# A change to a kernel

A Trainium2 kernel in Tile. Each change is traced through the code before it is run; then its result is given, and at the end why.

## The inputs

From the reference program:

~~~python
kernel_name = 'mk_perceiver_d1_seqx_r2_a373e8'
~~~

The reference program's inputs, by name, type and shape:

~~~text
x: float32 [8, 64, 512]
ctx_1024: float32 [8, 1601, 512]
mask_BxS2_if0: int32 [8, 1601]
L0_xattn_Wk: float32 [512, 512]
L0_xattn_bk: float32 [512]
L0_xattn_Wv: float32 [512, 512]
L0_xattn_bv: float32 [512]
L0_xattn_Wq: float32 [512, 512]
L0_xattn_bq: float32 [512]
L0_xattn_Woff: float32 [80, 512]
L0_xattn_boff: float32 [80]
L0_xattn_Wo: float32 [512, 512]
L0_xattn_bo: float32 [512]
L0_attn_log_A: float32 [512]
L0_attn_W_B: float32 [512, 512]
L0_attn_b_B: float32 [512]
L0_attn_W_C: float32 [512, 512]
L0_attn_b_C: float32 [512]
L0_attn_W_D: float32 [512, 512]
L0_attn_b_D: float32 [512]
L0_attn_log_dt: float32 [1]
L0_ffn_router_weight: float32 [16, 512]
L0_ffn_router_bias: float32 [16]
L0_ffn_w_gate: float32 [16, 256, 512]
L0_ffn_w_up: float32 [16, 256, 512]
L0_ffn_w_down: float32 [16, 512, 256]
~~~

## The kernel

This version passes the check below. Parts that the changes do not touch are left out, as marked.

~~~python
import math
from contextlib import ExitStack
import ml_dtypes
import numpy as np
import concourse.bass as bass
import concourse.bacc as bacc
import concourse.tile as tile
from concourse import mybir
from concourse.bass_utils import run_bass_kernel_spmd
from concourse.masks import make_identity
from concourse._compat import with_exitstack
F32 = mybir.dt.float32
F32R = mybir.dt.float32r
BF16 = mybir.dt.bfloat16
F16 = mybir.dt.float16
I32 = mybir.dt.int32
U32 = mybir.dt.uint32
AF = mybir.ActivationFunctionType
ALU = mybir.AluOpType
AX = mybir.AxisListType
PSUM = bass.MemoryType.PSUM
P = 128
B, Q, D = 8, 64, 512
T = B * Q
H, HD, NK = 16, 32, 5
S = 1601
NC = D // P
NT = T // P
HT = T // 2
E, I = 16, 256
LO_POS, HI_POS = 96, 1569
NQ = NK * Q
BLOCKS = [3, 3, 3, 2, 2, 2] + [1] * 4 + [0] * 6
ORDER = [0, 6, 1, 7, 2, 8, 3, 9, 4, 5]
UNITS = [r for r in ORDER for _ in range(BLOCKS[r])]
NU = len(UNITS)
FEW = [10, 11, 12, 13]
CAP = 32
NM = NU + len(FEW)
NOVER = 15
MAGIC = 12582912.0
NBLK = 13
class Work:
    def __init__(self, nc):
        self.nc = nc
    def split(self, hi, lo, src, lo_eng=None, hi_eng=None):
        nc = self.nc
        if hi_eng is None:
            nc.scalar.copy(hi, src)
        else:
            hi_eng.tensor_copy(hi, src)
        return (lo_eng or nc.vector).tensor_tensor(lo, src, hi, ALU.subtract)
    def mm3(self, out, lh, rh, steps, more_follow=False):
        n = len(steps)
        for i, k in enumerate(steps):
            lhi, llo = lh(k)
            rhi, rlo = rh(k)
            last = i == n - 1 and not more_follow
            self.nc.tensor.matmul(out, lhi, rlo, start=(i == 0), stop=False)
            self.nc.tensor.matmul(out, lhi, rhi, start=False, stop=False)
            self.nc.tensor.matmul(out, llo, rhi, start=False, stop=last)
def layernorms(nc, pool, xs, outs, tag, centred=None):
    V = nc.vector
    n = len(xs)
    mv = pool.tile([P, n, 2], F32, name=f"bmv{tag}", tag=f"bmv{n}")
    for i, x in enumerate(xs):
        st = pool.tile([P, 6], F32, name=f"bst{tag}{i}", tag="bst")
        V.bn_stats(st, x)
        V.bn_aggr(mv[:, i], st)
    if centred:
        for i, x in enumerate(xs):
            V.tensor_scalar(outs[i], x, mv[:, i, 0:1], None, ALU.subtract)
            centred(i, outs[i])
    ve = pool.tile([P, n], F32, name=f"ve{tag}", tag=f"ve{n}")
    V.tensor_scalar(ve, mv[:, :, 1], 1e-5, None, ALU.add)
    xh = pool.tile([P, n], F32, name=f"xh{tag}", tag=f"xh{n}")
    V.tensor_scalar(xh, ve, -0.5, None, ALU.mult)
    sh = pool.tile([P, n], I32, name=f"sh{tag}", tag=f"sh{n}")
    V.tensor_scalar(sh, ve.bitcast(I32), 1, None, ALU.arith_shift_right)
    y = pool.tile([P, n], F32, name=f"y{tag}", tag=f"y{n}")
    V.tensor_scalar(y.bitcast(I32), sh, -1.0, 1597463007.0, ALU.mult, ALU.add)
    t = pool.tile([P, n], F32, name=f"t{tag}", tag=f"t{n}")
    for _ in range(3):
        if n == 1:
            V.scalar_tensor_tensor(t, y, y, xh, ALU.mult, ALU.mult)
        else:
            V.tensor_tensor(t, y, y, ALU.mult)
            V.tensor_tensor(t, t, xh, ALU.mult)
        V.scalar_tensor_tensor(y, t, 1.5, y, ALU.add, ALU.mult)
    if not centred:
        for i, x in enumerate(xs):
            V.tensor_scalar(outs[i], x, mv[:, i, 0:1], y[:, i:i + 1], ALU.subtract, ALU.mult)
    return y
@with_exitstack
def tile_perceiver(ctx: ExitStack, tc: tile.TileContext, a, out, dbg=None):
    nc = tc.nc
    wk = Work(nc)
    dbg = dbg or {}
    V = nc.vector
    const = ctx.enter_context(tc.tile_pool(name="const", bufs=1))
    ident = const.tile([P, P], F32, name="ident")
    make_identity(nc, ident)
    x1 = const.tile([P, NT, D], F32, name="x1")
    xv = a["x"].rearrange("(t p) d -> p t d", p=P)
    cones = const.tile([P, 120], F32, name="cones")
    V.memset(cones, 1.0)
    farflag = const.tile([1, 1], I32, name="farflag")
    small = ctx.enter_context(tc.tile_pool(name="small", bufs=4))
    dram = ctx.enter_context(tc.tile_pool(name="dram", bufs=1, space=bass.MemoryType.DRAM))
    xn2d = dram.tile([T, D], F32, name="xn2d")
    ixd = dram.tile([NT, 80, P], F32, name="ixd")
    pools = {}
    def psum(stack, w, n):
        if w:
            pools["w"] = stack.enter_context(tc.tile_pool(name="psW", bufs=w, space=PSUM))
        pools["n"] = stack.enter_context(tc.tile_pool(name="psN", bufs=n, space=PSUM))
    def wide(nm):
        return pools["w"].tile([P, 1024], F32, name=nm, tag="w")
    def narrow(nm):
        return pools["n"].tile([P, 512], F32, name=nm, tag="n")
    def after(first, second):
        tc.add_manual_dep(second.ins, first.ins.name, mybir.DependencyInfo(
            mybir.DependencyClass.NoSync, mybir.DependencyReason.DATA), reason="order")
    def transposed(xn, hi, lo, tt, nm):
        ps = narrow(f"tr{nm}")
        for c in range(NC):
            nc.tensor.transpose(ps[:, c * P:(c + 1) * P], xn[:, c * P:(c + 1) * P], ident)
        v = ps.rearrange("p (c t) -> p c t", c=NC)
        wk.split(hi[:, :, tt * P:(tt + 1) * P], lo[:, :, tt * P:(tt + 1) * P], v)
    def route_constants():
        c = {}
        for nm, sh, dtp in (("rbR", [P, E], F32), ("c_iota", [P, P], F32), ("c_tri", [P, 2, P], BF16),
                            ("c_jlt", [P, 4, 4], F32), ("c_ndg", [P, 4, 4], F32), ("c_tok", [P, NT], F32),
                            ("c_idx", [P, P], F16), ("c_shift", [CAP, 4, P], BF16), ("c_few", [E, P], BF16),
                            ("c_rev", [1, E], BF16), ("c_c16", [P, P], BF16), ("c_rk", [E, 2, P], BF16),
                            ("c_ecol", [E, 1], BF16)):
            c[nm] = rt.tile(sh, dtp, name=nm)
            nc.sync.dma_start(c[nm], a[nm])
        return c
    rt = ctx.enter_context(tc.tile_pool(name="rt", bufs=1))
    pools["r"] = rt
    lg = rt.tile([P, NT, E], F32, name="lg")
    NK4 = NT * 4
    def r_(shape, nm, dtp=F32):
        return pools["r"].tile([P] + shape, dtp, name=nm, tag=nm)
    def route_half(h, rs):
        if h == 0:
            rs.update(sc=r_([NT, E], "scs"), ch=r_([NT, 4, 4], "ch"), oh=r_([NT, 4, E], "oh"),
                      msk=r_([NT, E], "msk", BF16), jblk=r_([NT, E], "jblk"), rank=r_([NT, E], "rank"),
                      posk=r_([NT, 4], "posk"), R=r_([NK4, P], "R", F16))
# ... lines 151 to 153 left out
        def f_(shape, nm, dtp=F32):
            return rt.tile([P] + shape, dtp, name=f"{nm}{h}", tag=f"{nm}{h}")
# ... lines 156 to 186 left out
        V.tensor_tensor(oh[:, n2].rearrange("p t k e -> p (t k) e"), iot[:, None, 0:E].to_broadcast(sh),
                        idf.rearrange("p t k -> p (t k)")[:, :, None].to_broadcast(sh), ALU.is_equal)
        with nc.allow_low_precision(reason="sums of four numbers 0 or 1 with at most one 1"):
            V.tensor_reduce(msk[:, n2], oh[:, n2].rearrange("p t k e -> p t e k"), axis=AX.X, op=ALU.add)
        pr = narrow(f"rank{h}")
        for t in range(2 * h, 2 * h + 2):
            o_ = pr[:, (t % 2) * E:(t % 2 + 1) * E]
            nc.tensor.matmul(o_, tri[:, 0], msk[:, t], start=True, stop=(t == 0))
            for s_ in range(t):
                nc.tensor.matmul(o_, tri[:, 1], msk[:, s_], start=False, stop=(s_ == t - 1))
        rs[f"pr{h}"] = pr
    def route_places(h, rs):
        oh, jblk, rank, posk, R = (rs[k] for k in ("oh", "jblk", "rank", "posk", "R"))
# ... lines 200 to 204 left out
        tmp = rt.tile([P, 2, 4, E], F32, name=f"tmp{h}", tag=f"tmp{h}")
# ... lines 206 to 211 left out
    def route_order(rs):
# ... lines 213 to 221 left out
        key = rt.tile([E, E + 1], F32, name="key", tag="key")
        V.tensor_copy(key, pk[:E, :E + 1])
        GT = rt.tile([E, E], BF16, name="GT", tag="GT")
# ... lines 225 to 228 left out
        OT = rt.tile([E, E], BF16, name="OT", tag="OT")
        V.tensor_scalar(OT, po[:E, :E], rs["c_tok"][:E, 0:1], -1.0, ALU.subtract, ALU.is_equal)
        OF = rt.tile([E, E], BF16, name="OF", tag="OF")
        V.scalar_tensor_tensor(OF, key[:, :E], 16.0 * (CAP + 1), OT, ALU.is_lt, ALU.mult)
        rc = rt.tile([E, 1], F32, name="rc", tag="rc")
        V.tensor_copy(rc, po[:E, E:E + 1])
        Oc = rt.tile([E, E], BF16, name="Oc", tag="Oc")
# ... lines 236 to 241 left out
        eri = rt.tile([1, E], I32, name="eri", tag="eri")
        V.tensor_copy(eri, pb[0:1, 2 * E:3 * E])
        blk = r_([E], "blk")
        V.tensor_scalar(blk, pk[:, :E], 1.0 / 2048.0, 0.49245, ALU.mult, ALU.add)
        V.tensor_scalar(blk, blk, MAGIC, -MAGIC, ALU.add, ALU.add)
        rs.update(pb=pb, eri=eri, blk=blk)
    def chosen(rs, un, n, nm):
        tmp = r_([NT, 4, E], "tmp")
        unk = r_([NK4], "unk")
        V.tensor_tensor(tmp, rs["oh"], un[:, :, None, :].to_broadcast([P, NT, 4, E]), ALU.mult)
        V.tensor_reduce(unk, tmp.rearrange("p t k e -> p (t k) e"), axis=AX.X, op=ALU.add)
        UO = r_([NK4, n], f"UO{nm}", F16)
        sh = [P, NK4, n]
        V.tensor_tensor(UO, rs["c_idx"][:, None, 1:n + 1].to_broadcast(sh), unk[:, :, None].to_broadcast(sh),
                        ALU.is_equal)
        return UO
    def slot_tokens(rs, UO, n):
        pt = narrow("slots")
        for i in range(NK4):
            nc.tensor.matmul(pt[:, :n], rs["R"][:, i], UO[:, i], start=(i == 0), stop=(i == NK4 - 1))
        return pt
    def slot_weights(rs, UO, n, nm):
        sh = [P, NK4, n]
        VW = r_([NK4, 3, n], f"VW{nm}", BF16)
        for i in range(3):
            V.tensor_tensor(VW[:, :, i], UO, rs["wp"][:, i, :, None].to_broadcast(sh), ALU.mult)
        pw = narrow(f"slotw{nm}")
        for i in range(NK4):
            nc.tensor.matmul(pw[:, :3 * n], rs["R1"][:, i], VW[:, i].rearrange("p v u -> p (v u)"),
                             start=(i == 0), stop=(i == NK4 - 1))
        s3 = r_([3, n], f"s3{nm}")
        V.tensor_copy(s3.rearrange("p v u -> p (v u)"), pw[:, :3 * n])
        return s3
    def summed(s3, sw):
        V.tensor_tensor(sw, s3[:, 0], s3[:, 1], ALU.add)
        V.tensor_tensor(sw, sw, s3[:, 2], ALU.add)
    def scatter_places(tok, sidx, emp):
        V.tensor_scalar(emp, tok, 0.5, 4096.0, ALU.is_lt, ALU.mult)
        return V.scalar_tensor_tensor(sidx, tok, -1.0, emp, ALU.add, ALU.add)
    def route_units(rs):
        pb, jblk = rs["pb"], rs["jblk"]
# ... lines 283 to 289 left out
        UO = chosen(rs, un, NM, "m")
        pt = slot_tokens(rs, UO, NM)
        gidx = r_([NU + 1], "gidx", I32)
        last = V.tensor_scalar(gidx[:, :NU], pt[:, :NU], -1.0, 0.0, ALU.add, ALU.max)
        tok = r_([NM], "tok")
        after(last, V.tensor_copy(tok, pt[:, :NM]))
        rs.update(gidx=gidx, UO=UO, tok=tok, tb=tb, last=last)
    def route_weights(rs):
        oh, sc, UO, R, tok, gidx = (rs[k] for k in ("oh", "sc", "UO", "R", "tok", "gidx"))
        sidx = r_([NU + 1], "sidx", I32)
        emp = r_([NU + 1], "emp")
        scatter_places(tok[:, :NU], sidx[:, :NU], emp[:, :NU])
        R1 = r_([NK4, P], "R1", BF16)
        after(rs["last"], V.tensor_scalar(R1, R, 1.0, None, ALU.min))
        tmp = r_([NT, 4, E], "tmpw")
        after(rs["last"], V.tensor_tensor(tmp, oh, sc[:, :, None, :].to_broadcast([P, NT, 4, E]), ALU.mult))
        wts = r_([NT, 4], "wts")
        wtf = wts.rearrange("p t k -> p (t k)")
        V.tensor_reduce(wtf, tmp.rearrange("p t k e -> p (t k) e"), axis=AX.X, op=ALU.add)
        wsum = r_([NT], "wsum")
        V.tensor_reduce(wsum, wts, axis=AX.X, op=ALU.add)
        V.tensor_scalar(wsum, wsum, 1e-20, None, ALU.add)
        V.reciprocal(wsum, wsum)
        V.tensor_tensor(wts, wts, wsum[:, :, None].to_broadcast([P, NT, 4]), ALU.mult)
        V.tensor_scalar(wts, wts, 2.5, None, ALU.mult)
        wp = r_([3, NK4], "wp", BF16)
        w1 = r_([NK4], "w1")
        V.tensor_copy(wp[:, 0], wtf)
        V.tensor_tensor(w1, wtf, wp[:, 0], ALU.subtract)
        V.tensor_copy(wp[:, 1], w1)
        V.tensor_tensor(wp[:, 2], w1, wp[:, 1], ALU.subtract)
        rs.update(wp=wp, R1=R1)
        s3 = slot_weights(rs, UO, NM, "m")
        sw = r_([NU + 1], "sw")
        summed(s3[:, :, :NU], sw[:, :NU])
        nf = len(FEW)
        few = rt.tile([CAP, 5, nf], BF16, name="few", tag="few")
        hund = rt.tile([CAP, nf], F32, name="hund", tag="hund")
        tf = tok[:CAP, NU:NM]
        V.tensor_scalar(hund, tf, 1.0 / 16.0, -0.46875, ALU.mult, ALU.add)
        V.tensor_scalar(hund, hund, MAGIC, -MAGIC, ALU.add, ALU.add)
        V.tensor_scalar(few[:, 0], hund, 16.0, None, ALU.mult)
        V.scalar_tensor_tensor(few[:, 1], hund, -16.0, tf, ALU.mult, ALU.add)
        V.tensor_copy(few[:, 2:], s3[:CAP, :, NU:NM])
        pf = narrow("few")
        for g in range(nf):
            nc.tensor.matmul(pf[:, :5], rs["c_shift"][:, g], few[:, :, g], start=(g == 0), stop=(g == nf - 1))
        f5 = r_([5], "f5")
        V.tensor_copy(f5, pf[:, :5])
        tfew = r_([1], "tfew")
        V.tensor_tensor(tfew, f5[:, 0:1], f5[:, 1:2], ALU.add)
        V.tensor_scalar(gidx[:, NU:], tfew, -1.0, 0.0, ALU.add, ALU.max)
        scatter_places(tfew, sidx[:, NU:], emp[:, NU:])
        summed(f5[:, 2:, None], sw[:, NU:])
        over = r_([E], "over")
        V.tensor_tensor(over, rs["blk"], rs["tb"][:, 0], ALU.subtract)
        V.tensor_scalar(over, over, 0.0, None, ALU.max)
        oend = r_([E], "oend")
        V.tensor_tensor_scan(oend, rs["c_tri"][:, 1, :E], over, 0.0, ALU.mult, ALU.add)
        nov = rt.tile([1, 1], I32, name="nov", tag="nov")
        V.tensor_copy(nov, oend[0:1, E - 1:E])
        rs.update(sw=sw, sidx=sidx, over=over, oend=oend, nov=nov)
    def route_beyond(rs):
        jblk, tb, over, oend, iot = (rs[k] for k in ("jblk", "tb", "over", "oend", "c_iota"))
        ob = r_([E], "ob")
        V.tensor_tensor(ob, oend, over, ALU.subtract)
        V.scalar_tensor_tensor(ob, ob, 1.0, tb[:, 0], ALU.add, ALU.subtract)
        un, inm = r_([NT, E], "un"), r_([NT, E], "inm")
        shE = [P, NT, E]
        V.tensor_tensor(inm, jblk, tb[:, 0, None, :].to_broadcast(shE), ALU.is_ge)
        V.tensor_tensor(un, jblk, ob[:, None, :].to_broadcast(shE), ALU.add)
        V.tensor_tensor(un, un, inm, ALU.mult)
        UO = chosen(rs, un, NOVER, "o")
        tok = r_([NOVER], "toko")
        V.tensor_copy(tok, slot_tokens(rs, UO, NOVER)[:, :NOVER])
        gidx, sidx, emp, sw = (r_([NOVER], f"{n}o", d) for n, d in (("gidx", I32), ("sidx", I32), ("emp", F32),
                                                                    ("sw", F32)))
        V.tensor_scalar(gidx, tok, -1.0, 0.0, ALU.add, ALU.max)
        scatter_places(tok, sidx, emp)
        summed(slot_weights(rs, UO, NOVER, "o"), sw)
        ex1 = r_([NOVER, E], "ex1")
        V.tensor_tensor(ex1, oend[:, None, :].to_broadcast([P, NOVER, E]),
                        iot[:, 0:NOVER, None].to_broadcast([P, NOVER, E]), ALU.is_le)
        exf = r_([NOVER], "exf")
        V.tensor_reduce(exf, ex1, axis=AX.X, op=ALU.add)
        exi = r_([NOVER], "exi", I32)
        V.tensor_scalar(exi, exf, 15.0, None, ALU.min)
        return gidx, sidx, sw, exi
    def layers(general, rs):
        xs = ExitStack()
        psum(xs, 3, 2)
        xp = xs.enter_context(tc.tile_pool(name="xp", bufs=1))
        w8 = xs.enter_context(tc.tile_pool(name="w8", bufs=1))
        rawp = xs.enter_context(tc.tile_pool(name="rawp", bufs=2))
        def load_split(nm, shape, pool, tag=None, lo_engs=(nc.gpsimd,)):
            raw = rawp.tile(shape, F32, name=f"{nm}r", tag="raw")
            hi = pool.tile(shape, F32R, name=f"{nm}h", tag=(tag or nm) + "h")
            lo = pool.tile(shape, F32R, name=f"{nm}l", tag=(tag or nm) + "l")
            n = shape[1] // len(lo_engs)
            for i, eng in enumerate(lo_engs):
                cs = slice(i * n, (i + 1) * n)
                nc.sync.dma_start(raw[:, cs], a[nm][:, cs])
            for i, eng in enumerate(lo_engs):
                cs = slice(i * n, (i + 1) * n)
                wk.split(hi[:, cs], lo[:, cs], raw[:, cs], lo_eng=eng)
            return hi, lo
        def load(nm, shape, pool, dtp=F32):
            t_ = pool.tile(shape, dtp, name=nm)
            nc.sync.dma_start(t_, a[nm])
            return t_
        ap_ = xs.enter_context(tc.tile_pool(name="ap", bufs=2 if general else 3))
        qT = xp.tile([P, NC, T], F32, name="qT")
        flags = xp.tile([80, 2], F32, name="flags")
        kv = {}
        al = ExitStack()
        kvp = al.enter_context(tc.tile_pool(name="kvp", bufs=2 if general else 4))
        crp = al.enter_context(tc.tile_pool(name="crp", bufs=2))
        def load_ctx(b, src=None):
            cr = crp.tile([P, NC, P], F32, name=f"cr{b}", tag="cr")
            nc.sync.dma_start(cr, a["ctxw"][b] if src is None else src)
            return cr
        def project_kv(b, src=None):
            cr = load_ctx(b, src)
            ch = crp.tile([P, NC, P], F32R, name=f"ch{b}", tag="ch")
            cl = crp.tile([P, NC, P], F32R, name=f"cl{b}", tag="cl")
            wk.split(ch, cl, cr, lo_eng=nc.gpsimd)
            kv[b] = kvp.tile([P, 2, D], F32, name=f"kv{b}", tag="kv")
            for j, (wh, wl) in enumerate((wkk, wvv)):
                ps = narrow(f"kvp{b}{j}")
                wk.mm3(ps, lambda c: (ch[:, c, :], cl[:, c, :]),
                       lambda c: (wh[:, c, :], wl[:, c, :]), range(NC))
                V.tensor_tensor(kv[b][:, j], ps, bkv[:, j], ALU.add)
        with ExitStack() as es:
            ep = es.enter_context(tc.tile_pool(name="ep", bufs=1))
            ip = es.enter_context(tc.tile_pool(name="ip", bufs=2))
# ... lines 425 to 427 left out
            for t in range(2, 4):
                nc.sync.dma_start(x1[:, t, :], xv[:, t, :])
            bq = load("bqT", [P, NC], ep)
            woff = load_split("WoffT", [P, NC, 80], ep, None, (V,))
            wkk = load_split("WkT", [P, NC, D], w8, "wa", (nc.gpsimd, nc.gpsimd))
            boff = load("boff", [80, 2], ep)
            mk = load("maskT", [P, 13, B], ep, I32)
            loc = load("c_loc", [80, Q], ep)
            wvv = load_split("WvT", [P, NC, D], w8, "wb", (nc.gpsimd, nc.gpsimd))
            npos = load("c_npos", [P, 1], xp)
            bkv = load("bkv", [P, 2, D], xp)
            Lf = ep.tile([80, B, Q], F32, name="Lf")
            Lif = ep.tile([80, B, Q], F32, name="Lif")
            def two_parts(nm):
                t_ = ap_.tile([P, 2, NC, HT], F32R, name=f"{nm}hl", tag="A")
                return t_[:, 0], t_[:, 1]
            def lengths():
                mf = ep.tile([P, 13, B], F32, name="mf")
                V.tensor_scalar(mf, mk, -1.0, 1.0, ALU.mult, ALU.add)
                ml = ep.tile([P, B], F32, name="ml")
# ... lines 448 to 450 left out
                L = ep.tile([80, B], F32, name="L")
                V.tensor_scalar(L, lps[:80, :B], -1.0, None, ALU.add)
                V.tensor_copy(Lf, L[:, :, None].to_broadcast([80, B, Q]))
                Li = ep.tile([80, B], F32, name="Li")
                V.reciprocal(Li, L)
                V.tensor_copy(Lif, Li[:, :, None].to_broadcast([80, B, Q]))
            for h in range(2):
                xnh, xnl = two_parts(f"xn{h}")
                xn = [ip.tile([P, D], F32, name=f"xn{2 * h + tt}", tag=f"xn{tt}", bufs=1) for tt in range(2)]
# ... lines 460 to 462 left out
                if h == 0:
                    lengths()
                hs = slice(h * HT, (h + 1) * HT)
                qTh, qTl = two_parts(f"qT{h}")
                for e2 in range(2):
                    ps = narrow(f"qps{h}{e2}")
                    for ee in range(2):
                        e = 2 * e2 + ee
                        wk.mm3(ps[:, ee * HT:(ee + 1) * HT],
                               lambda c: (wq[0][:, c, e * P:(e + 1) * P],
                                          wq[1][:, c, e * P:(e + 1) * P]),
                               lambda c: (xnh[:, c, :], xnl[:, c, :]), range(NC))
                        nc.scalar.activation(qT[:, e, hs], ps[:, ee * HT:(ee + 1) * HT],
                                             AF.Identity, bias=bq[:, e:e + 1])
                    wk.split(qTh[:, 2 * e2:2 * e2 + 2, :], qTl[:, 2 * e2:2 * e2 + 2, :],
                             qT[:, 2 * e2:2 * e2 + 2, hs])
                po = narrow(f"po{h}")
                wk.mm3(po[:80, :HT], lambda c: (woff[0][:, c], woff[1][:, c]),
                       lambda c: (qTh[:, c, :], qTl[:, c, :]), range(NC))
                raw = ip.tile([80, HT], F32, name=f"ix{h}", tag="ix")
                V.tensor_scalar(raw, po[:80, :HT], boff[:, 0:1], boff[:, 1:2], ALU.add, ALU.add)
# ... lines 484 to 487 left out
                u = ip.tile([80, HT], F32, name=f"u{h}", tag="u")
# ... lines 489 to 500 left out
                fl = ip.tile([80, HT], F32, name=f"fl{h}", tag="fl")
# ... lines 502 to 507 left out
        vp = al.enter_context(tc.tile_pool(name="vp", bufs=4))
        qp = al.enter_context(tc.tile_pool(name="qp", bufs=2))
        lp = al.enter_context(tc.tile_pool(name="lp", bufs=1))
        wself = rawp.tile([P, 8, P], F32, name="wself", tag="raw")
        nc.sync.dma_start(wself, a["c_wsel"])
        wsel = lp.tile([P, 8, P], F32R, name="wsel")
        nc.scalar.copy(wsel, wself)
        ssel = load("c_ssel", [P, 60], lp)
        borow = load("bo", [P, D], lp)
        wo = load_split("WoT", [P, NC, D], lp)
        def row_weights(t, q4, minus_pos):
            A = ap_.tile([P, 20, P], F32, name=f"A{t}{q4}", tag="A")
            Af = A.rearrange("p i t -> p (i t)")
            src = ixd[t, q4 * 20:(q4 + 1) * 20].rearrange("(o k) t -> o (k t)", o=1)
            nc.sync.dma_start(Af, src.to_broadcast([P, 20 * P]))
            nc.scalar.activation(Af, Af, AF.Abs, bias=minus_pos)
            V.tensor_scalar(Af, Af, -1.0, 0.0, ALU.add, ALU.min)
            return A
        def sample(t, q4, j, A):
            ps = wide(f"s{t}{q4}{j}").rearrange("p (b n) -> p b n", b=2)[:, :, :NQ]
            for bb in range(2):
                for hh in range(4):
                    col = (q4 * 4 + hh) * HD
                    nc.tensor.matmul(ps[hh * 32:(hh + 1) * 32, bb],
                                     kv[2 * t + bb][:, j, col:col + HD],
                                     A[:, hh * 5:(hh + 1) * 5, bb * Q:(bb + 1) * Q],
                                     start=True, stop=True, tile_position=(0, hh * 32))
            return ps
        def product(t, q4, pk):
            pr = qp.tile([P, 2, NQ], F32, name=f"pr{t}{q4}", tag="pr")
            qv = qT[:, q4, t * P:(t + 1) * P].rearrange("p (b q) -> p b q", b=2)
            V.tensor_tensor(pr.rearrange("p b (k q) -> p b k q", k=NK),
                            pk.rearrange("p b (k q) -> p b k q", k=NK),
                            qv[:, :, None, :].to_broadcast([P, 2, NK, Q]), ALU.mult)
            return pr
        def score(q4, prs, scp):
            for qq, pr in ((q4 - 1, prs[0]), (q4, prs[1])):
                for bb in range(2):
                    g = bb * 2 + qq % 2
                    nc.tensor.matmul(scp[g * 32:(g + 1) * 32, :NQ],
                                     ssel[:, 28 - 4 * (qq // 2):60 - 4 * (qq // 2)], pr[:, bb],
                                     start=(qq < 2), stop=(qq >= 2), tile_position=(0, g * 32))
        def softmax(t, scp):
            sv = scp[:, :NQ].rearrange("p (k q) -> p k q", k=NK)
            mn = small.tile([P, Q], F32, name=f"mn{t}", tag="mn")
            V.tensor_reduce(mn, sv.rearrange("p k q -> p q k"), axis=AX.X, op=ALU.min)
            ex = qp.tile([P, NK, Q], F32, name=f"ex{t}", tag="ex")
            V.tensor_tensor(ex, sv, mn[:, None, :].to_broadcast([P, NK, Q]), ALU.subtract)
            nc.scalar.activation(ex, ex, AF.Exp, scale=-0.5 / math.sqrt(HD))
            sm = small.tile([P, Q], F32, name=f"sm{t}", tag="sm")
            V.tensor_reduce(sm, ex.rearrange("p k q -> p q k"), axis=AX.X, op=ALU.add)
            rc = small.tile([P, Q], F32, name=f"rc{t}", tag="rc")
# ... lines 560 to 562 left out
            ah = qp.tile([P, NQ], F32R, name=f"ah{t}", tag="ah", bufs=1)
            al_ = qp.tile([P, NQ], F32R, name=f"al{t}", tag="al", bufs=1)
            wk.split(ah, al_, ex.rearrange("p k q -> p (k q)"))
            return ah, al_
        def weigh(t, q4, at, svq, cT):
            pb = wide(f"pb{t}{q4}").rearrange("p (b n) -> p b n", b=2)[:, :, :NQ]
            for bb in range(2):
                w = wsel[:, bb * 4 + q4, :]
                nc.tensor.matmul(pb[:, bb], w, at[0], start=True, stop=False)
                nc.tensor.matmul(pb[:, bb], w, at[1], start=False, stop=True)
            pm = qp.tile([P, 2, NQ], F32, name=f"pm{t}{q4}", tag="pm")
            V.tensor_tensor(pm, pb, svq, ALU.mult)
            V.tensor_reduce(cT[:, q4].rearrange("p (b q) -> p b q", b=2),
                            pm.rearrange("p b (k q) -> p b q k", k=NK), axis=AX.X, op=ALU.add)
        def new_cT(t):
            return lp.tile([P, NC, P], F32, name=f"cT{t}", tag="cT")
        def output(t, cT):
            cTh = lp.tile([P, NC, P], F32R, name=f"cTh{t}", tag="cTh")
            cTl = lp.tile([P, NC, P], F32R, name=f"cTl{t}", tag="cTl")
            wk.split(cTh, cTl, cT)
            nc.gpsimd.tensor_tensor(x1[:, t, :], x1[:, t, :], borow, ALU.add)
            po = narrow(f"wo{t}")
            wk.mm3(po, lambda c: (cTh[:, c, :], cTl[:, c, :]),
                   lambda c: (wo[0][:, c, :], wo[1][:, c, :]), range(NC))
            V.tensor_tensor(x1[:, t, :], po, x1[:, t, :], ALU.add)
        ssw = {}
        def ss_weights(i):
            if i == 0:
                ssw["b"] = load_split("WBT", [P, NC, D], w8, "wa")
            elif i == 1:
                ssw["d"] = load_split("WDT", [P, NC, D], w8, "wb")
            else:
                raw = rawp.tile([P, NC, D], F32, name="WCTr", tag="raw")
                nc.sync.dma_start(raw, a["WCT"])
                hi = ap_.tile([P, NC, D], F32R, name="WCTh", tag="A")
                lo = ap_.tile([P, NC, D], F32R, name="WCTl", tag="A")
                wk.split(hi, lo, raw)
                ssw["c"] = hi, lo
        if not general:
            steps = [(t, q4) for t in range(NT) for q4 in range(4)]
            n = len(steps)
            A = {0: row_weights(0, 0, npos), 1: row_weights(0, 1, npos)}
            svs, prs, scps, att, cTs = {}, {}, {}, {}, {}
            for i in range(n + 5):
                if i + 2 < n:
                    A[i + 2] = row_weights(*steps[i + 2], npos)
                if i < n:
# ... lines 610 to 613 left out
                    prs[i] = product(t, q4, pk)
                    pv = sample(t, q4, 1, A.pop(i))
                    svs[i] = vp.tile([P, 2, NQ], F32, name=f"svq{t}{q4}", tag="svq")
                    nc.scalar.copy(svs[i], pv)
                    if q4 % 2:
                        score(q4, (prs.pop(i - 1), prs.pop(i)), scps[t])
                    if q4 == 3:
                        att[t] = softmax(t, scps.pop(t))
                if i >= 4 and i - 4 < n:
                    t, q4 = steps[i - 4]
                    if q4 == 0:
                        cTs[t] = new_cT(t)
                    weigh(t, q4, att[t], svs.pop(i - 4), cTs[t])
                    if q4 == 3:
                        output(t, cTs.pop(t))
                if i in (1, 3, 5, 7):
                    project_kv(4 + i // 2)
                if i in (8, 10, n):
                    ss_weights({8: 0, 10: 1}.get(i, 2))
                if i == 6:
                    rs.update(route_constants())
        else:
            for t in range(NT):
                acc = lp.tile([P, 2, 4, 2, NQ], F32, name=f"acc{t}", tag="acc")
                V.memset(acc, 0.0)
                with tc.For_i(0, NBLK, 1) as i:
                    far = qp.tile([P, 1], F32, name=f"far{t}", tag="far")
# ... lines 641 to 644 left out
                    for q4 in range(4):
                        A = row_weights(t, q4, far)
# ... lines 647 to 660 left out
        if not general:
            fm = small.tile([80, 1], F32, name="flagm", tag="flagm")
# ... lines 663 to 668 left out
        sp = xs.enter_context(tc.tile_pool(name="sp", bufs=1))
        s2h = [xs.enter_context(tc.tile_pool(name=f"s2{h}", bufs=1)) for h in range(2)]
        s2t = xs.enter_context(tc.tile_pool(name="s2t", bufs=2))
        scol = load("scol", [P, 9], sp)
        m0 = load("c_m0", [P, HT], sp)
        bcd = load("bcd", [P, 2, D], sp)
        wr = load("WrT", [P, NC, E], sp)
        dt = sp.tile([P, 1], F32, name="dt")
        nc.scalar.activation(dt, scol[:, 8:9], AF.Exp)
        abar = sp.tile([P, NC], F32, name="abar")
# ... lines 679 to 681 left out
        am = sp.tile([P, NC, HT], F32, name="am")
        nc.gpsimd.tensor_tensor(am, m0[:, None, :].to_broadcast([P, NC, HT]),
                                abar[:, :, None].to_broadcast([P, NC, HT]), ALU.mult)
        bsum = sp.tile([P, D], F32, name="bsum")
# ... lines 686 to 688 left out
        def ss_in(h):
            s2 = s2h[h]
            xh = s2.tile([P, NC, HT], F32R, name=f"sxh{h}", tag="sxh")
            xl = s2.tile([P, NC, HT], F32R, name=f"sxl{h}", tag="sxl")
            xn = [s2.tile([P, D], F32, name=f"sxn{2 * h + tt}", tag=f"sxn{tt}") for tt in range(2)]
            layernorms(nc, small, [x1[:, 2 * h + tt, :] for tt in range(2)], xn, f"s{h}")
            for tt in range(2):
                t = 2 * h + tt
                transposed(xn[tt], xh, xl, tt, f"s{t}")
                nc.gpsimd.tensor_tensor(x1[:, t, :], x1[:, t, :], bsum, ALU.add)
            st[h] = (xh, xl)
        def ss_state(h):
            s2 = s2h[h]
            xh, xl = st[h]
            bu = s2.tile([P, NC, HT], F32, name=f"bu{h}", tag="bu")
            xsc = s2.tile([P, NC, HT], F32, name=f"xsc{h}", tag="xsc")
            xsh = s2.tile([P, NC, HT], F32R, name=f"xsh{h}", tag="xsh")
            xsl = s2.tile([P, NC, HT], F32R, name=f"xsl{h}", tag="xsl")
            for c2 in range(2):
                ps = narrow(f"bu{h}{c2}")
                for cc in range(2):
                    c = 2 * c2 + cc
                    cs = slice(c * P, (c + 1) * P)
                    pc = ps[:, cc * HT:(cc + 1) * HT]
                    wk.mm3(pc, lambda k: (wb[0][:, k, cs], wb[1][:, k, cs]),
                           lambda k: (xh[:, k], xl[:, k]), range(NC))
                    V.tensor_scalar(bu[:, c], pc, scol[:, 4 + c:5 + c], dt, ALU.add, ALU.mult)
                    V.tensor_tensor_scan(xsc[:, c], am[:, c], bu[:, c], 0.0, ALU.mult, ALU.add)
                cs = slice(2 * c2, 2 * c2 + 2)
                wk.split(xsh[:, cs], xsl[:, cs], xsc[:, cs])
            st[h] = (xh, xl, xsh, xsl)
        def ss_out(t):
            xh, xl, xsh, xsl = st[t // 2]
            ts = slice((t % 2) * P, (t % 2 + 1) * P)
            ps = narrow(f"y{t}")
            parts = [(xh, xl, wd, k) for k in range(NC)] + [(xsh, xsl, wc, k) for k in range(NC)]
            wk.mm3(ps, lambda i: (i[0][:, i[3], ts], i[1][:, i[3], ts]),
                   lambda i: (i[2][0][:, i[3]], i[2][1][:, i[3]]), parts)
            V.tensor_tensor(x1[:, t, :], x1[:, t, :], ps, ALU.add)
        def ff_in(t):
            s2 = s2h[t // 2]
            nc.sync.dma_start(out[t * P:(t + 1) * P, :], x1[:, t, :])
            xc = s2.tile([P, D], F32, name=f"fxc{t}", tag=f"sxn{t % 2}")
            pl = narrow(f"lg{t}")
            def logits(i, xc):
                pt = narrow(f"ftr{t}")
                for c in range(NC):
                    nc.tensor.transpose(pt[:, c * P:(c + 1) * P], xc[:, c * P:(c + 1) * P], ident)
                fT = s2t.tile([P, NC, P], F32, name=f"fT{t}", tag="fT")
                nc.scalar.copy(fT.rearrange("p c t -> p (c t)"), pt)
                for c in range(NC):
                    nc.tensor.matmul(pl[:, :E], fT[:, c], wr[:, c], start=(c == 0), stop=(c == NC - 1))
            rstd = layernorms(nc, small, [x1[:, t, :]], [xc], f"f{t}", logits)
            V.tensor_scalar(lg[:, t], pl[:, :E], rstd, None, ALU.mult)
            xn = s2t.tile([P, D], F32, name=f"fxn{t}", tag="fxn")
# ... lines 744 to 759 left out
        route_half(1, rs)
        if "x2" in dbg and not general:
            nc.sync.dma_start(dbg["x2"].rearrange("(t p) d -> p t d", p=P), x1)
        route_order(rs)
        route_places(1, rs)
        route_units(rs)
        xs.close()
    def experts(general, rs):
        ms = ExitStack()
        psum(ms, 0, 8)
        g_ = "g" if general else ""
        er2 = rt.tile([1, E], I32, name="er2", tag="er2")
        after(rs["last"], V.tensor_copy(er2, rs["eri"]))
        pools["r"] = ms.enter_context(tc.tile_pool(name="rm", bufs=1))
        route_weights(rs)
        mr = ms.enter_context(tc.tile_pool(name="mr", bufs=2))
        mg = ms.enter_context(tc.tile_pool(name="mg", bufs=2))
        md = ms.enter_context(tc.tile_pool(name="md", bufs=2))
        mx = ms.enter_context(tc.tile_pool(name="mx", bufs=3))
        mq = ms.enter_context(tc.tile_pool(name="mq", bufs=1))
        NGU = NC * D
        NW = NGU + 2 * D
        first_idx = rs["eri"][0:1, 0:1]
        class Weights:
            def __init__(self, nm, idx):
                self.nm, self.idx = f"{nm}{g_}", idx
            def source(self):
                e = nc.values_load(self.idx, engines=[mybir.EngineType.SP], min_val=0, max_val=15,
                                   skip_runtime_bounds_check_because="an expert's number")
                return a["moe"][bass.ds(e, 1)].rearrange("o p w -> p (o w)")
            def load(self):
                src = self.source()
                self.raw = []
                for p_ in range(3):
                    r = mr.tile([P, 1024], F32, name=f"mr{self.nm}{p_}", tag=f"mr{p_}")
                    nc.sync.dma_start(r, src[:, p_ * 1024:(p_ + 1) * 1024])
                    self.raw.append(r)
            def split(self, part):
                nm = self.nm
                if part == 0:
                    self.gh = mg.tile([P, NGU], F32R, name=f"gh{nm}", tag="gh")
                    self.gl = mg.tile([P, NGU], F32R, name=f"gl{nm}", tag="gl")
                    self.dh = md.tile([P, 2 * D], F32R, name=f"dh{nm}", tag="dh")
                    self.dl = md.tile([P, 2 * D], F32R, name=f"dl{nm}", tag="dl")
                if part < 2:
                    cs = slice(part * 1024, (part + 1) * 1024)
                    h, l = self.gh[:, cs], self.gl[:, cs]
                else:
                    h, l = self.dh, self.dl
                s_ = wk.split(h, l, self.raw[part])
                if self.idx is first_idx:
                    after(rs["last"], s_)
        class Whole(Weights):
            def load(self):
                src = self.source()
                self.raw = mq.tile([P, NW], F32, name=f"mq{self.nm}", tag=f"mq{self.nm}")
                for p_ in range(3):
                    cs = slice(p_ * 1024, (p_ + 1) * 1024)
                    nc.sync.dma_start(self.raw[:, cs], src[:, cs])
        class Unit:
            def __init__(self, nm, w, gidx, sidx, sw):
                self.nm, self.w, self.gidx, self.sidx, self.sw = f"{nm}{g_}", w, gidx, sidx, sw
            def gather(self):
                self.xg = mx.tile([P, D], F32, name=f"xg{self.nm}", tag="xg", bufs=5)
                nc.gpsimd.indirect_dma_start(
                    out=self.xg, out_offset=None, in_=xn2d,
                    in_offset=bass.IndirectOffsetOnAxis(ap=self.gidx, axis=0))
            def rows(self):
                self.xh = mx.tile([P, NC, P], F32R, name=f"mxh{self.nm}", tag="mxh")
                self.xl = mx.tile([P, NC, P], F32R, name=f"mxl{self.nm}", tag="mxl")
                transposed(self.xg, self.xh, self.xl, 0, f"m{self.nm}")
            def gate_up(self, half):
                w = self.w
                if half == 0:
                    self.pg = narrow(f"pg{self.nm}")
                for c in (2 * half, 2 * half + 1):
                    ws = slice(c * D, (c + 1) * D)
                    nc.tensor.matmul(self.pg, self.xh[:, c], w.gl[:, ws], start=(c == 0), stop=False)
                    nc.tensor.matmul(self.pg, self.xh[:, c], w.gh[:, ws], start=False, stop=False)
                    nc.tensor.matmul(self.pg, self.xl[:, c], w.gh[:, ws], start=False, stop=(c == NC - 1))
            def act(self):
                self.hs = mx.tile([P, I], F32, name=f"hs{self.nm}", tag="hs")
                nc.scalar.activation(self.hs, self.pg[:, :I], AF.Silu)
                V.tensor_tensor(self.hs, self.hs, self.pg[:, I:], ALU.mult)
            def turned(self):
                ph = narrow(f"ph{self.nm}")
                for c in range(2):
                    nc.tensor.transpose(ph[:, c * P:(c + 1) * P], self.hs[:, c * P:(c + 1) * P], ident)
                return ph[:, :I]
            def turn(self):
                self.hh = mx.tile([P, I], F32R, name=f"hh{self.nm}", tag="hh")
                self.hl = mx.tile([P, I], F32R, name=f"hl{self.nm}", tag="hl")
                wk.split(self.hh, self.hl, self.turned())
            def down(self):
                w = self.w
                self.py = narrow(f"py{self.nm}")
                wk.mm3(self.py, lambda c: (self.hh[:, c * P:(c + 1) * P], self.hl[:, c * P:(c + 1) * P]),
                       lambda c: (w.dh[:, c * D:(c + 1) * D], w.dl[:, c * D:(c + 1) * D]), range(2))
            def store(self):
                y = mx.tile([P, D], F32, name=f"y{self.nm}", tag="y", bufs=2)
                nc.scalar.activation(y, self.py, AF.Copy, scale=self.sw)
                nc.gpsimd.indirect_dma_start(
                    out=out, out_offset=bass.IndirectOffsetOnAxis(ap=self.sidx, axis=0),
                    in_=y, in_offset=None, compute_op=ALU.add, bounds_check=T - 1, oob_is_err=False)
        class Shared(Unit):
            def quads(self, ps, lhs, k0, kn):
                for k in kn:
                    for g in range(4):
                        gs = slice(g * CAP, (g + 1) * CAP)
                        nc.tensor.matmul(ps[gs, :], lhs[:, k - k0, gs], self.w[g].raw[:, k * D:(k + 1) * D],
                                         start=(k == k0), stop=(k == k0 + lhs.shape[1] - 1),
                                         tile_position=(0, g * CAP))
            def rows(self):
                ps = narrow(f"tr{self.nm}")
                for c in range(NC):
                    nc.tensor.transpose(ps[:, c * P:(c + 1) * P], self.xg[:, c * P:(c + 1) * P], ident)
                self.xT = mx.tile([P, NC, P], F32, name=f"mxT{self.nm}", tag="mxh")
                nc.scalar.copy(self.xT.rearrange("p c t -> p (c t)"), ps)
            def gate_up(self, half):
                if half == 0:
                    self.pg = narrow(f"pg{self.nm}")
                self.quads(self.pg, self.xT, 0, (2 * half, 2 * half + 1))
            def turn(self):
                self.hT = mx.tile([P, 2, P], F32, name=f"mhT{self.nm}", tag="hh")
                nc.scalar.copy(self.hT.rearrange("p c t -> p (c t)"), self.turned())
            def down(self):
                self.py = narrow(f"py{self.nm}")
                self.quads(self.py, self.hT, NC, (NC, NC + 1))
        def run_units(U, loads):
            n = len(U)
            ws, first = [], {}
            for i, un in enumerate(U):
                if isinstance(un.w, Weights) and un.w not in ws:
                    first[i] = len(ws)
                    ws.append(un.w)
            todo = list(ws if loads is None else loads)
            def do(i, f, *args):
                if 0 <= i < n:
                    getattr(U[i], f)(*args)
            def wdo(i, f, *args):
                if i in first:
                    getattr(ws[first[i]], f)(*args)
            def wload(k):
                while todo and (k >= len(ws) or ws[k] in todo):
                    todo.pop(0).load()
            LEAD = 1
            wload(LEAD - 1)
            for i in range(-4, n + 3):
                if i + 2 in first:
                    wload(first[i + 2] + LEAD)
                do(i + 4, "gather")
                do(i - 1, "act")
                wdo(i + 2, "split", 0)
                do(i, "gate_up", 0)
                do(i - 1, "turn")
                do(i - 2, "store")
                wdo(i + 2, "split", 1)
                do(i, "gate_up", 1)
                do(i + 1, "rows")
                wdo(i + 2, "split", 2)
                do(i - 1, "down")
        gidx, sidx, sw = rs["gidx"], rs["sidx"], rs["sw"]
        rw = {r: Weights(f"r{r}", first_idx if r == 0 else er2[0:1, r:r + 1]) for r in ORDER}
        fw = [Whole(f"f{g}", er2[0:1, r:r + 1]) for g, r in enumerate(FEW)]
        def at(u):
            return gidx[:, u:u + 1], sidx[:, u:u + 1], sw[:, u:u + 1]
        units = [Unit(u, rw[r], *at(u)) for u, r in enumerate(UNITS)]
        units.insert(NU - 1, Shared("f", fw, *at(NU)))
        loads = [rw[r] for r in ORDER]
        for g, k in enumerate((8, 7, 5, 3)):
            loads.insert(k, fw[3 - g])
        run_units(units, loads)
        def over_units(by, x0, x1_):
            gi, si, sw_, exi = by
            run_units([Unit(f"x{x}", Weights(f"x{x}", exi[0:1, x:x + 1]), gi[:, x:x + 1], si[:, x:x + 1],
                            sw_[:, x:x + 1]) for x in range(x0, x1_)], None)
        if general:
            over_units(route_beyond(rs), 0, NOVER)
        else:
            nover = nc.values_load(rs["nov"][0:1, 0:1], min_val=0, max_val=NOVER,
                                   skip_runtime_bounds_check_because="only compared")
            with tc.If(nover > 0):
                by = route_beyond(rs)
                over_units(by, 0, 3)
                with tc.If(nover > 3):
                    over_units(by, 3, 6)
                    with tc.If(nover > 6):
                        over_units(by, 6, NOVER)
        ms.close()
        pools["r"] = rt
    state = {}
    layers(False, state)
# ... lines 952 to 957 left out
def layout(x, ctx_1024, mask_BxS2_if0, **w):
# ... lines 959 to 961 left out
    def lhs(m):
        n, k = m.shape
        return np.ascontiguousarray(m.T.reshape(k // P, P, n).transpose(1, 0, 2))
    def percol(v):
        return np.ascontiguousarray(v.reshape(-1, P).T)
    d = {"x": np.ascontiguousarray(x.reshape(T, D))}
    cw = np.concatenate([ctx[:, :LO_POS], ctx[:, HI_POS:]], axis=1)
# ... lines 969 to 1017 left out
    d["c_shift"] = sf.astype(ml_dtypes.bfloat16)
    fw = np.zeros((E, P), f)
    fw[FEW] = 1.0
    d["c_few"] = fw.astype(ml_dtypes.bfloat16)
    d["c_rev"] = (E - 1 - np.arange(E, dtype=f))[None].astype(bf16)
    d["c_c16"] = np.full((P, P), 16.0, f).astype(bf16)
    first = [1 + (UNITS + FEW).index(r) if r in UNITS + FEW else 0 for r in range(E)]
    rk = np.stack([np.array(BLOCKS, f), np.array(first, f)], axis=1)
    d["c_rk"] = np.ascontiguousarray(np.broadcast_to(rk[:, :, None], (E, 2, P))).astype(bf16)
# ... lines 1027 to 1032 left out
    d["c_loc"] = np.ascontiguousarray(np.broadcast_to(np.arange(Q, dtype=f)[None], (80, Q)))
    ws = np.zeros((P, 8, P), f)
    for bb in range(2):
        for q4 in range(4):
            for h4 in range(4):
                ws[32 * (2 * bb + q4 % 2) + 4 * (q4 // 2) + h4, bb * 4 + q4, h4 * 32:(h4 + 1) * 32] = 1.0
    d["c_wsel"] = ws
    ss = np.zeros((P, 60), f)
    ss[np.arange(P), 28 + np.arange(P) // 32] = 1.0
    d["c_ssel"] = ss
    return d
def kernel(**inputs):
    arrays = layout(**inputs)
    nc = bacc.Bacc("TRN2", target_bir_lowering=False, num_devices=1)
    aps = {n: nc.dram_tensor(n, v.shape, mybir.dt.from_np(v.dtype), kind="ExternalInput").ap()
           for n, v in arrays.items()}
    out = nc.dram_tensor("out", (T, D), F32, kind="ExternalOutput").ap()
    with tile.TileContext(nc, schedule_with_timeline_sim=True) as tc:
        tile_perceiver(tc, aps, out)
    r = run_bass_kernel_spmd(nc, [arrays], core_ids=[0])
    return np.asarray(r.results[0]["out"]).reshape(B, Q, D)
~~~

## The check

Each version is built for the chip and then run in the instruction-level simulator with its race detector on. The run must end, and the outputs must be finite and agree with the reference within bounds. A version can fail by a data race, a semaphore race, a deadlock, NaN or inf, wrong values, a read of memory that it has not written, or a refusal by the build. The simulator fills memory that was never written with NaN and refuses most reads of bytes that still belong to an earlier tile. Tile gives a tile its slot at its first write; tiles of one tag take their slots in the order in which the code first writes them, while other ready work may be reordered; a deadlock over slots is found when the kernel is built.

## Change 1, to the kernel above

~~~diff
--- before.py
+++ after.py
@@ -36,6 +36,7 @@
 NU = len(UNITS)
 FEW = [10, 11, 12, 13]
 CAP = 32
+FEWAT = [4, 7, 10, 13]
 NM = NU + len(FEW)
 NOVER = 15
 MAGIC = 12582912.0
@@ -296,11 +297,11 @@
         rs.update(gidx=gidx, UO=UO, tok=tok, tb=tb, last=last)
     def route_weights(rs):
         oh, sc, UO, R, tok, gidx = (rs[k] for k in ("oh", "sc", "UO", "R", "tok", "gidx"))
-        sidx = r_([NU + 1], "sidx", I32)
+        sidx, sw = rs["sidx"], rs["sw"]
         emp = r_([NU + 1], "emp")
         scatter_places(tok[:, :NU], sidx[:, :NU], emp[:, :NU])
         R1 = r_([NK4, P], "R1", BF16)
-        after(rs["last"], V.tensor_scalar(R1, R, 1.0, None, ALU.min))
+        V.tensor_scalar(R1, R, 1.0, None, ALU.min)
         tmp = r_([NT, 4, E], "tmpw")
         after(rs["last"], V.tensor_tensor(tmp, oh, sc[:, :, None, :].to_broadcast([P, NT, 4, E]), ALU.mult))
         wts = r_([NT, 4], "wts")
@@ -320,7 +321,6 @@
         V.tensor_tensor(wp[:, 2], w1, wp[:, 1], ALU.subtract)
         rs.update(wp=wp, R1=R1)
         s3 = slot_weights(rs, UO, NM, "m")
-        sw = r_([NU + 1], "sw")
         summed(s3[:, :, :NU], sw[:, :NU])
         nf = len(FEW)
         few = rt.tile([CAP, 5, nf], BF16, name="few", tag="few")
@@ -348,7 +348,7 @@
         V.tensor_tensor_scan(oend, rs["c_tri"][:, 1, :E], over, 0.0, ALU.mult, ALU.add)
         nov = rt.tile([1, 1], I32, name="nov", tag="nov")
         V.tensor_copy(nov, oend[0:1, E - 1:E])
-        rs.update(sw=sw, sidx=sidx, over=over, oend=oend, nov=nov)
+        rs.update(over=over, oend=oend, nov=nov)
     def route_beyond(rs):
         jblk, tb, over, oend, iot = (rs[k] for k in ("jblk", "tb", "over", "oend", "c_iota"))
         ob = r_([E], "ob")
@@ -768,10 +768,10 @@
         ms = ExitStack()
         psum(ms, 0, 8)
         g_ = "g" if general else ""
+        pools["r"] = ms.enter_context(tc.tile_pool(name="rm", bufs=1))
         er2 = rt.tile([1, E], I32, name="er2", tag="er2")
-        after(rs["last"], V.tensor_copy(er2, rs["eri"]))
-        pools["r"] = ms.enter_context(tc.tile_pool(name="rm", bufs=1))
-        route_weights(rs)
+        erf = [rt.tile([1, 1], I32, name=f"erf{g}", tag=f"erf{g}") for g in range(4)]
+        rs.update(sidx=r_([NU + 1], "sidx", I32), sw=r_([NU + 1], "sw"))
         mr = ms.enter_context(tc.tile_pool(name="mr", bufs=2))
         mg = ms.enter_context(tc.tile_pool(name="mg", bufs=2))
         md = ms.enter_context(tc.tile_pool(name="md", bufs=2))
@@ -809,6 +809,8 @@
                 s_ = wk.split(h, l, self.raw[part])
                 if self.idx is first_idx:
                     after(rs["last"], s_)
+                    if part == 0:
+                        after(s_, V.tensor_copy(er2, rs["eri"]))
         class Whole(Weights):
             def load(self):
                 src = self.source()
@@ -840,7 +842,7 @@
             def act(self):
                 self.hs = mx.tile([P, I], F32, name=f"hs{self.nm}", tag="hs")
                 nc.scalar.activation(self.hs, self.pg[:, :I], AF.Silu)
-                V.tensor_tensor(self.hs, self.hs, self.pg[:, I:], ALU.mult)
+                self.hu = V.tensor_tensor(self.hs, self.hs, self.pg[:, I:], ALU.mult)
             def turned(self):
                 ph = narrow(f"ph{self.nm}")
                 for c in range(2):
@@ -885,14 +887,13 @@
             def down(self):
                 self.py = narrow(f"py{self.nm}")
                 self.quads(self.py, self.hT, NC, (NC, NC + 1))
-        def run_units(U, loads):
+        def run_units(U, hooks={}):
             n = len(U)
             ws, first = [], {}
             for i, un in enumerate(U):
                 if isinstance(un.w, Weights) and un.w not in ws:
                     first[i] = len(ws)
                     ws.append(un.w)
-            todo = list(ws if loads is None else loads)
             def do(i, f, *args):
                 if 0 <= i < n:
                     getattr(U[i], f)(*args)
@@ -900,8 +901,8 @@
                 if i in first:
                     getattr(ws[first[i]], f)(*args)
             def wload(k):
-                while todo and (k >= len(ws) or ws[k] in todo):
-                    todo.pop(0).load()
+                if k < len(ws):
+                    ws[k].load()
             LEAD = 1
             wload(LEAD - 1)
             for i in range(-4, n + 3):
@@ -909,6 +910,8 @@
                     wload(first[i + 2] + LEAD)
                 do(i + 4, "gather")
                 do(i - 1, "act")
+                if i in hooks:
+                    hooks[i](U[i - 1] if i > 0 else None)
                 wdo(i + 2, "split", 0)
                 do(i, "gate_up", 0)
                 do(i - 1, "turn")
@@ -920,19 +923,23 @@
                 do(i - 1, "down")
         gidx, sidx, sw = rs["gidx"], rs["sidx"], rs["sw"]
         rw = {r: Weights(f"r{r}", first_idx if r == 0 else er2[0:1, r:r + 1]) for r in ORDER}
-        fw = [Whole(f"f{g}", er2[0:1, r:r + 1]) for g, r in enumerate(FEW)]
+        fw = [Whole(f"f{g}", erf[g][0:1, 0:1]) for g, r in enumerate(FEW)]
         def at(u):
             return gidx[:, u:u + 1], sidx[:, u:u + 1], sw[:, u:u + 1]
         units = [Unit(u, rw[r], *at(u)) for u, r in enumerate(UNITS)]
         units.insert(NU - 1, Shared("f", fw, *at(NU)))
-        loads = [rw[r] for r in ORDER]
-        for g, k in enumerate((8, 7, 5, 3)):
-            loads.insert(k, fw[3 - g])
-        run_units(units, loads)
+        def load_few(g):
+            def f(u):
+                after(u.hu, V.tensor_copy(erf[g], rs["eri"][0:1, FEW[g]:FEW[g] + 1]))
+                fw[g].load()
+            return f
+        hooks = {i: load_few(g) for g, i in enumerate(FEWAT)}
+        hooks[0] = lambda u: route_weights(rs)
+        run_units(units, hooks)
         def over_units(by, x0, x1_):
             gi, si, sw_, exi = by
             run_units([Unit(f"x{x}", Weights(f"x{x}", exi[0:1, x:x + 1]), gi[:, x:x + 1], si[:, x:x + 1],
-                            sw_[:, x:x + 1]) for x in range(x0, x1_)], None)
+                            sw_[:, x:x + 1]) for x in range(x0, x1_)])
         if general:
             over_units(route_beyond(rs), 0, NOVER)
         else:
~~~

### Trace

1. The hunks in the diff's order.
   - `FEWAT = [4, 7, 10, 13]`: a new list of loop indices.
   - `route_weights`: `sidx` and `sw` come from `rs`, the ordering edge on `R1` goes, and the tile call for `sw` and the two `rs` entries go.
   - `experts` head: pool `rm` opens earlier. `er2` ([1,16] I32, pool `rt`, tag `er2`) loses its write here. Four [1,1] I32 tiles `erf0..erf3` are new, `sidx` and `sw` are made here, and the call to `route_weights` goes.
   - `Weights.split`: for the first expert, part 0 gains `V.tensor_copy(er2, rs["eri"])`.
   - `act`: keeps the instruction as `self.hu`.
   - `run_units`: `loads` and `todo` go, `hooks` comes, and `wload(k)` loads `ws[k]` directly.
   - `fw` takes its index from `erf[g]`. `load_few` copies and loads at i = 4, 7, 10, 13, and hook 0 runs `route_weights`.
   - `over_units`: drops the second argument.

2. The unit table. `BLOCKS` gives 3,3,3,2,2,2,1,1,1,1, so `NU` = 19, and `UNITS` = 0,0,0,6,1,1,1,7,2,2,2,8,3,3,9,4,4,5,5. The `Shared` unit is inserted at 18, so n = 20. `first` becomes {0:0, 3:1, 4:2, 7:3, 8:4, 11:5, 12:6, 14:7, 15:8, 17:9}. The `Shared` unit's `w` is a list, so the `isinstance` test skips it. `ws` has ten entries, one per expert in `ORDER`.

3. `sidx` and `sw`. Could a `store` read them before they are written? `at(u)` only slices the tiles. `hooks[0]` runs at i = 0, and the first `do(i - 2, "store")` that acts is at i = 2, for unit 0. By then `scatter_places(tok[:, :NU], sidx[:, :NU], ...)` and `summed(s3[:, :, :NU], sw[:, :NU])` are in the trace, and column NU is written in the same function. The gather index `gidx[:, NU:]` is written in hook 0 too, while the `Shared` gather comes at i = 14 (`do(i + 4, "gather")`). The columns of `gidx` used earlier were written in `route_units`. This closes.

4. `erf`. Hook at i = 4: `do(3, "act")` stands above the hook, so `U[3].hu` exists. At 7, 10 and 13 the units are 6, 9 and 12, all plain `Unit`s with `hu`. `V.tensor_copy(erf[g], rs["eri"][0:1, FEW[g]:FEW[g] + 1])` is a [1,1] I32 copy in SBUF, legal on the Vector engine, and `fw[g].load()` comes after it with `values_load(self.idx, ...)` on the same tile. Write precedes read. The last `raw` is loaded at 13, and `Shared.gate_up` reads it at 18. Each `Whole` has its own tag `mq...`, so no slot is shared. This closes.

5. `er2`. Which instruction writes it, and is it before the first read? The only remaining write is in `split`:
   `if self.idx is first_idx: ... if part == 0: after(s_, V.tensor_copy(er2, rs["eri"]))`.
   The identity test holds for `rw[0]`, because the same object `first_idx` is passed. That split is called by `wdo(i + 2, "split", 0)` with i + 2 = 0, that is at i = -2.
   The reads are `values_load(er2[0:1, r:r + 1])` inside `source()`, called by `load()` for every expert but 0.

6. Running the loop by hand.
   - Before the loop: `wload(LEAD - 1)` = `wload(0)` loads `ws[0]`, index `eri[0:1, 0:1]`. Nothing of `er2` is touched.
   - i = -4: i + 2 = -2 is not in `first`; gather of unit 0.
   - i = -3: -1 is not in `first`; gather of unit 1.
   - i = -2: 0 is in `first`, so `wload(first[0] + LEAD)` = `wload(1)` and `ws[1].load()` runs. `ws[1]` is expert rank 6, with index `er2[0:1, 6:7]`. Its `values_load` on SP is traced here. Next come the gather of unit 2, an empty `act`, no hook (keys are 0, 4, 7, 10, 13), and only then `wdo(0, "split", 0)` with the copy into `er2`.
   The read of `er2[0, 6]` therefore stands before its only write in program order.

7. Could the scheduler still place the copy first? Dependencies are formed from the order of accesses in the code: at the read there is no earlier writer of this tile, so no read-after-write edge exists. The later copy becomes a write after that read and has to wait for it. The added edge `after(s_, copy)` only puts the copy behind a Vector instruction. No order can make the read see the copied value. In the kernel before the change, `V.tensor_copy(er2, rs["eri"])` stood in the head of `experts`, ahead of every load, and that statement is removed.

8. Does anything else write those bytes under that name? `er2` is created in `experts` by `rt.tile([1, E], I32, name="er2", tag="er2")`, and the printed first call is with `state` from `layers(False, state)`. The left-out lines of the routing functions run before this tile exists. `eri` is a separate tag. So the first read finds a tile with no write at all, whose bytes are fill or another tile's. Later reads (i = 1, `wload(2)`) come after the copy and are sound.

9. Would this appear as wrong values instead? The read value would pick the DRAM row `a["moe"][bass.ds(e, 1)]` with the runtime bounds check skipped, so garbage could also be a wrong expert or an address outside the 16 experts. The read of unwritten memory itself comes earlier. A refusal by the build of a tile read before its first write is conceivable, since a slot is given at the first write.

10. The remaining places. `mr` tags have bufs = 2. At i = -2 `ws[1]` takes the second slot. At i = 1 `ws[2]` needs the slot of `ws[0]`, whose three splits were traced at i = -2. No cycle appears. `R1` losing its ordering edge leaves its data dependencies on `R` in place. `route_weights` at i = 0 takes two narrow tiles from the eight-slot `n` tag, each read by copies that follow directly. `over_units` runs with `hooks={}`; its index `exi` is written in `route_beyond`, before the loads. All close.

11. Weighing: the one fault is certain on every schedule. The SP register load of `er2[0, 6]` for `ws[1]` precedes the only write of `er2`. It is met at the second weight load, before any expert output is stored. The forecast is a read of memory never written, with a build refusal of the same read as the lesser possibility.

Verdict before the run: it reads memory that it has not written, or goes out of bounds (chance of passing: 3 in 100).

### Result

The version read memory that it had not written, or went out of bounds.

~~~text
RuntimeError: Attempt to read data for sbuf tensor er2_2224 (id: 351) accessed memory that's uninitialized
~~~

## Trying a fix

Steps 6 and 7 found it: `er2_2224` in the message is the `er2` tile. At i = -2, `wload(1)` reads `er2[0:1, 6:7]` before `split` part 0 holds its only write. A repair must trace that split before the load, keeping the copy behind `s_`.

~~~diff
--- before.py
+++ after.py
@@ -907,6 +907,4 @@
             wload(LEAD - 1)
             for i in range(-4, n + 3):
-                if i + 2 in first:
-                    wload(first[i + 2] + LEAD)
                 do(i + 4, "gather")
                 do(i - 1, "act")
@@ -914,4 +912,6 @@
                     hooks[i](U[i - 1] if i > 0 else None)
                 wdo(i + 2, "split", 0)
+                if i + 2 in first:
+                    wload(first[i + 2] + LEAD)
                 do(i, "gate_up", 0)
                 do(i - 1, "turn")
~~~

`wload(0)` uses `eri`, so part 0 of the first split needs nothing from `er2`; its copy now precedes every load that reads `er2`. The two slots of each `mr` tag suffice, because `ws[k + 1]` reuses the slot of `ws[k - 1]`, whose three splits stand in an earlier iteration. At i = 10 and 13 the hook's load now precedes the ordinary one, without a cycle. The left-out general branch and a hidden second fault are the remaining risks. Chance of passing: 87 in 100.

The patched version passed the check.

The pass confirms that the first read of `er2` now follows its write; the patched version was not run on a chip. The patch cures the fault and keeps the whole change. The "must" above is too strict: copying `er2` before the first load that reads it would also mend the read, but the copy would then no longer stand behind `s_`. It gives up any overlap of expert 6's load with the first `split` part 0, since the index waits for the copy behind `s_`. No other printed place needs the same mend: the `erf` copies and `exi` are written before their loads.

## Why change 1 failed

The deciding rule is the language's: dependencies follow the order of accesses in the code, so a read traced ahead of its only writer gets no edge that makes it wait for that writer. The earlier kernel was protected by the copy at the head of `experts`, ahead of every load.

A chip would be harmed (not run): `er2` would hold leftover bytes, the code skips the runtime bounds check, and the index selects the expert's weights in DRAM. The result could be a wrong expert or an invalid address, which the Trainium skill's page on debugging hangs gives as a cause of DMA aborts.

The trace in hindsight. The verdict before the run was right. Steps 6 and 7 decided it, and both hold: the first by walking the prologue by hand, the second by showing that no schedule could help.

The recount agrees: `NU` 19, n 20, `first` with ten entries, hook units 3, 6, 9 and 12, and the `Shared` unit gathered at i = 14. Step 5's "every expert but 0" holds only for the ten experts in `ORDER`: experts 10 to 13 take their index from `erf`, as step 4 has it.

The message settles step 9's doubt: the build accepted the read and the simulator refused it. The pass of the patched version fits steps 3, 4 and 10, which closed `sidx`, `sw`, `erf` and the slots. Step 8 mentions left-out routing lines but does not rest on them, since `er2` is created in `experts`. Its "printed first call" is wrong if it means a call of `experts`: only `layers(False, state)` is printed.

To carry over. When a tile's only write moves from a function's head into a stage of a software-pipelined loop, run the prologue trips by hand and check that the write is traced before each prefetch that reads the tile.
